# A change to a kernel

A Trainium2 kernel in raw Bass. Each change is traced through the code before it is run; then its result is given, and at the end why.

## The inputs

From the reference program:

~~~python
kernel_name = 'mk_gnn_resnorm_d4_gnn_r8_d339b7'
~~~

The reference program's inputs, by name, type and shape:

~~~text
x: float32 [6250, 128]
src: int32 [106250]
dst: int32 [106250]
edge_type_4: int32 [106250]
edge_weight1: float32 [106250, 1]
node_type_3: int32 [6250]
L0_gnn_W: float32 [128, 128]
L0_gnn_W_self: float32 [128, 128]
L0_gnn_a_in: float32 [4, 64]
L0_gnn_a_out: float32 [4, 64]
L0_gnn_bias: float32 [128]
L0_gnn_ln_gamma: float32 [128]
L0_gnn_ln_beta: float32 [128]
L1_gnn_W_in: float32 [3, 128, 128]
L1_gnn_b_in: float32 [3, 128]
L1_gnn_Wk: float32 [2, 3, 128, 128]
L1_gnn_bk: float32 [2, 3, 128]
L1_gnn_Wq: float32 [2, 3, 128, 128]
L1_gnn_bq: float32 [2, 3, 128]
L1_gnn_Wv: float32 [2, 3, 128, 128]
L1_gnn_bv: float32 [2, 3, 128]
L1_gnn_Wa: float32 [2, 3, 128, 128]
L1_gnn_ba: float32 [2, 3, 128]
L1_gnn_a_rel: float32 [2, 4, 4, 32, 32]
L1_gnn_m_rel: float32 [2, 4, 4, 32, 32]
L1_gnn_mu: float32 [2, 4, 4]
L1_gnn_skip: float32 [2, 3]
L2_gnn_W: float32 [128, 128]
L2_gnn_b: float32 [128]
L3_gnn_edge_w: float32 [1, 128]
L3_gnn_edge_b: float32 [128]
L3_gnn_w1: float32 [128, 128]
L3_gnn_b1: float32 [128]
L3_gnn_w2: float32 [128, 128]
L3_gnn_b2: float32 [128]
L3_gnn_res_w: float32 [128, 128]
L3_gnn_res_b: float32 [128]
L3_gnn_eps: float32 [1]
L3_gnn_gamma: float32 [128]
L3_gnn_beta: float32 [128]
~~~

## The kernel

This version passes the check below. Parts that the changes do not touch are left out, as marked.

~~~python
from contextlib import ExitStack
import concourse.bass as bass
from concourse import mybir
P = 128
N = 6250
E = 106250
D = 128
H = 4
HD = D // H
R = 4
T = 3
NB = -(-N // P)
NP = NB * P
EC = -(-E // (P * 16)) * 16
NT = 880
assert (P * EC + NB * (P - 1)) // P <= NT and P * EC >= E
NTP = 896
TB = NTP // 32
CH = 8
NI = NT // CH // 2
EI = EC // CH // 2
BIG = 1.0e30
RW = 4
# ... lines 24 to 31 left out
ds = bass.ds
# ... lines 33 to 70 left out
def old(c, by=2):
# ... lines 72 to 104 left out
def load_inputs(nc, g, a):
    with Space(nc, "ld") as s:
        loaded, made, chain, cast = s.sem("loaded"), s.sem("made"), s.sem("chain"), s.sem("cast")
        keys = s.sb("keys", [P, 3, EC], I32)
        types = s.sb("types", [P, NB], I32)
        lo = s.sb("lo", [P, EC], I32)
        hi = s.sb("hi", [P, EC], I32)
        full = E // EC
        block = s.block()
        @block.sync
        def _(sp):
# ... lines 116 to 118 left out
            for k, src in enumerate((a.src, a.dst, a.edge_type)):
                sp.dma_start(keys[0:full, k, :], src[0:full * EC].rearrange("(p c) -> p c", c=EC)).then_inc(loaded, 16)
                sp.dma_start(keys[full:full + 1, k, 0:E - full * EC],
                             src[full * EC:E].rearrange("(p c) -> p c", p=1)).then_inc(loaded, 16)
            w = a.edge_weight.rearrange("e o -> (e o)")
            sp.dma_start(g.EW[0:full, :], w[0:full * EC].rearrange("(p c) -> p c", c=EC)).then_inc(loaded, 16)
            sp.dma_start(g.EW[full:full + 1, 0:E - full * EC],
                         w[full * EC:E].rearrange("(p c) -> p c", p=1)).then_inc(loaded, 16)
# ... lines 127 to 240 left out
                      skip_group_check=True).then_inc(counted, 1)
            pe.wait_ge(chain, 1)
            pe.matmul(pt[:, 0:NB], g.ones[:, :], g.CNT[:, k, :], start=True, stop=True).then_inc(summed, 1)
            pe.matmul(pu[:, 0:NB], g.before[:, :], g.CNT[:, k, :], start=True, stop=True).then_inc(summed, 1)
            pe.wait_ge(summed, 3)
            for q in (0, 1):
                pe.matmul(pn[:, q, 0:HT], g.ones[0:NB, :], full[:, q * HT:(q + 1) * HT],
                          start=True, stop=True).then_inc(summed, 1)
def place_edges(nc, g, k, slots, tag):
    with Space(nc, tag) as s:
        staged, hot_lo, hot_hi, turned, copied_b = (s.sem(x) for x in ("staged", "hot_lo", "hot_hi", "turned", "copied_b"))
        copied_f, equal, kept, tally = s.sem("copied_f"), s.sem("equal"), s.sem("kept"), s.sem("tally")
        tallied, carried, seen_ok, found = s.sem("tallied"), s.sem("carried"), s.sem("seen_ok"), s.sem("found")
        picked, ranked, index_ok, small = s.sem("picked"), s.sem("ranked"), s.sem("index_ok"), s.sem("small")
        sent = [s.sem(f"sent{q}") for q in range(4)]
        cleared, reset_ok, zeroed = s.sem("cleared"), s.sem("reset_ok"), s.sem("zeroed")
        dig = s.sb("dig", [P, 2, CH, 2])
        rec = s.sb("rec", [P, 2, CH, RW])
        olo = s.sb("olo", [P, 2, CH, P], BF16)
        ohi = s.sb("ohi", [P, 2, CH, NB], BF16)
        otb = s.sb("otb", [P, 2, CH, P], BF16)
        otf = s.sb("otf", [P, 2, CH, P])
        bm = s.sb("bm", [P, 2, CH, P], BF16)
        before = s.sb("before", [P, CH, P])
        reset = s.sb("reset", [P, NB, CH + 1])
        seq = s.sb("seq", [P, 2, NB, CH + 1])
        seen = s.sb("seen", [P, 2, NB, CH + 1])
        hits = s.sb("hits", [P, 2, CH, NB])
        pos = s.sb("pos", [P, 2, CH])
        posi = s.sb("posi", [P, 2, 3, CH], I32)
        idx = s.sb("idx", [P, 2, CH], U32)
        zrow = s.sb("zrow", [P, NT * RW])
        pt = s.ps("pt", [P, 1, CH, P], BF16)
        pe_q = s.ps("pe_q", [P, CH, P])
        pd = s.ps("pd", [P, 2, 512])
        pr = s.ps("pr", [P, 2, 512])
        waited = s.sem("waited")
        block = s.block()
        @block.sync
        def _(sp):
            sp.wait_ge(zeroed, 1)
            for q in range(4):
                sp.dma_start(slots[q].rearrange("(p c) w -> p (c w)", p=P), zrow[:, :]).then_inc(cleared, 16)
            sp.wait_ge(cleared, 64)
        @block.vector
        def _(v):
            v.memset(zrow[:, :], 0.0).then_inc(zeroed, 1)
            v.memset(reset[:, :, :], 1.0).then_inc(reset_ok, 1)
            v.wait_ge(reset_ok, 1)
            v.memset(reset[:, :, 0:1], 0.0)
            for j in range(CH):
                v.tensor_copy(before[:, j, :], g.before[:, :])
            v.tensor_copy(seen[:, 1, :, CH], g.START[:, k, :]).then_inc(seen_ok, 1)
            def stage(c, i, b):
                move(v, dig[:, b, :, :], g.DIG[:, k, ds(c * CH, CH), :]).then_inc(staged, 1)
            def low_digits(c, i, b):
                v.wait_ge(staged, c + 1)
                if old(c):
                    v.wait_ge(tally, c - 1)
                compare(v, olo[:, b, :, :], g.iota_b[:, :], dig[:, b, :, 0:1]).then_inc(hot_lo, 1)
            def high_digits(c, i, b):
                if old(c):
                    v.wait_ge(found, c - 1)
                compare(v, ohi[:, b, :, :], g.iota_b[:, 0:NB], dig[:, b, :, 1:2]).then_inc(hot_hi, 1)
            def keep_earlier(c, i, b):
                v.wait_ge(equal, c + 1)
                v.tensor_tensor(bm[:, b, :, :], pe_q[:, :, :], before[:, :, :], ALU.mult).then_inc(kept, 1)
            def count_up(c, i, b):
                v.wait_ge(seen_ok, c + 1)
                v.tensor_copy(seq[:, b, :, 0], seen[:, 1 - b, :, CH])
                v.wait_ge(tally, c + 1)
                v.tensor_copy(seq[:, b, :, 1:CH + 1],
                              pd[:, b, 0:CH * NB].rearrange("p (j h) -> p h j", j=CH)).then_inc(carried, 1)
                v.wait_ge(carried, c + 1)
                v.tensor_tensor_scan(seen[:, b, :, :].rearrange("p h j -> p (h j)"),
                                     reset[:, :, :].rearrange("p h j -> p (h j)"),
                                     seq[:, b, :, :].rearrange("p h j -> p (h j)"), 0.0,
                                     ALU.mult, ALU.add).then_inc(seen_ok, 1)
            def finish(c, i, b):
                v.wait_ge(found, c + 1)
                v.tensor_tensor(hits[:, b, :, :], pr[:, b, 0:CH * NB].rearrange("p (j h) -> p j h", j=CH),
                                ohi[:, b, :, :], ALU.mult).then_inc(picked, 1)
                if old(c):
                    for q in range(4):
                        v.wait_ge(sent[q], (c - 1) * (CH // 4 * 16))
                move(v, rec[:, b, :, 0], g.NODE[:, 1 - k, ds(c * CH, CH)])
                v.wait_ge(picked, c + 1)
                v.tensor_reduce(pos[:, b, :], hits[:, b, :, :], AX.X, ALU.add).then_inc(ranked, 1)
                v.tensor_scalar(rec[:, b, :, 1], g.DIG[:, k, ds(c * CH, CH), 0], 1.0, None, ALU.add)
                v.wait_ge(ranked, c + 1)
                v.tensor_copy(posi[:, b, 0, :], pos[:, b, :]).then_inc(small, 1)
                move(v, rec[:, b, :, 2], g.ET[:, ds(c * CH, CH)])
                v.wait_ge(small, c * 2 + 1)
                v.tensor_scalar(posi[:, b, 1, :], posi[:, b, 0, :], P - 1, None, ALU.bitwise_and)
                v.tensor_scalar(posi[:, b, 2, :], posi[:, b, 0, :], 7, None, ALU.arith_shift_right).then_inc(small, 1)
                move(v, rec[:, b, :, 3], g.EW[:, ds(c * CH, CH)])
                v.wait_ge(small, c * 2 + 2)
                v.scalar_tensor_tensor(out=idx[:, b, :], in0=posi[:, b, 1, :], scalar=float(NT),
                                       in1=posi[:, b, 2, :], op0=ALU.mult, op1=ALU.add).then_inc(index_ok, 1)
            pipeline(v, 2 * EI, (low_digits, 1), (keep_earlier, 0), (finish, -1), (high_digits, 1), (count_up, 0), (stage, 2))
        @block.tensor
        def _(pe):
            def turn(c, i, b):
                pe.wait_ge(hot_lo, c + 1)
                if old(c, 1):
                    pe.wait_ge(copied_f, c)
                    pe.wait_ge(copied_b, c)
                for j in range(CH):
                    last = pe.transpose(pt[:, 0, j, :], olo[:, b, j, :], g.ident_b[:, :])
                last.then_inc(turned, 1)
            def count(c, i, b):
                pe.wait_ge(hot_hi, c + 1)
                if old(c):
                    pe.wait_ge(carried, c - 1)
                for j in range(CH):
                    last = pe.matmul(pd[:, b, j * NB:(j + 1) * NB], olo[:, b, j, :], ohi[:, b, j, :],
                                     start=True, stop=True)
                last.then_inc(tally, 1)
            def equal_digits(c, i, b):
                pe.wait_ge(copied_b, c + 1)
                if old(c, 1):
                    pe.wait_ge(kept, c)
                for j in range(CH):
                    last = pe.matmul(pe_q[:, j, :], otb[:, b, j, :], otb[:, b, j, :], start=True, stop=True)
                last.then_inc(equal, 1)
            def find(c, i, b):
                pe.wait_ge(copied_f, c + 1)
                pe.wait_ge(kept, c + 1)
                pe.wait_ge(seen_ok, c + 2)
                if old(c):
                    pe.wait_ge(picked, c - 1)
                for j in range(CH):
                    pe.matmul(pr[:, b, j * NB:(j + 1) * NB], otf[:, b, j, :], seen[:, b, :, j],
                              start=True, stop=False)
                    last = pe.matmul(pr[:, b, j * NB:(j + 1) * NB], bm[:, b, j, :], ohi[:, b, j, :],
                                     start=False, stop=True)
                last.then_inc(found, 1)
            pipeline(pe, 2 * EI, (turn, 1), (equal_digits, 1), (count, 1), (find, 0))
        @block.scalar
        def _(act):
            def chunk(c, i, b, first):
                act.wait_ge(turned, c + 1)
                if not first:
                    act.wait_ge(found, c - 1)
                act.activation(otb[:, b, :, :], pt[:, 0, :, :], ACT.Copy).then_inc(copied_b, 1)
                act.activation(otf[:, b, :, :], pt[:, 0, :, :], ACT.Copy).then_inc(copied_f, 1)
            pairs(act, EI, chunk)
        @block.gpsimd
        def _(pool):
            pool.wait_ge(cleared, 64)
            passed = Passed(pool, waited)
            def chunk(c, i, b, first):
# ... lines 393 to 402 stand in the diff
                pool.wait_ge(sent[q], EC // 4 * 16)
def slot_tables(nc, g, k, slots, flags, tag):
    with Space(nc, tag) as s:
        loaded, chain, turned, back, out = s.sem("loaded"), s.sem("chain"), s.sem("turned"), s.sem("back"), s.sem("out")
        copied = s.sem("copied")
        part = [s.sb(f"part{q}", [P, NTP * RW]) for q in range(4)]
        xl = s.sb("xl", [P, TB * P])
        fl = s.sb("fl", [P, TB, P])
        pt = s.ps("pt", [P, 2, 512])
        block = s.block()
        local4 = part[1]
        lastx = part[2][:, :].rearrange("p (t e) -> p t e", e=P)
        @block.sync
        def _(sp):
            for q in range(4):
                sp.dma_start(part[q][:, 0:NT * RW], slots[q].rearrange("(p c) w -> p (c w)", p=P)).then_inc(loaded, 16)
            sp.wait_ge(chain, 9)
            sp.dma_start(flags, fl[:, :, :].rearrange("p t e -> p (t e)")).then_inc(out, 16)
            sp.wait_ge(loaded, 64)
            sp.wait_ge(out, 16)
        @block.vector
        def _(v):
            link = Chain(v, chain)
            v.wait_ge(loaded, 64)
            w = NT * RW
            v.tensor_tensor(part[0][:, 0:w], part[0][:, 0:w], part[1][:, 0:w], ALU.add)
            link(v.tensor_tensor(part[2][:, 0:w], part[2][:, 0:w], part[3][:, 0:w], ALU.add))
            link(v.tensor_tensor(part[0][:, 0:w], part[0][:, 0:w], part[2][:, 0:w], ALU.add))
            r = part[0][:, 0:w].rearrange("p (t w) -> p t w", w=RW)
            v.tensor_copy(g.OTHER[:, k, 0:NT], r[:, :, 0])
            v.memset(g.LOCAL[:, k, NT:NTP], -1.0)
            link(v.tensor_scalar(g.LOCAL[:, k, 0:NT], r[:, :, 1], -1.0, None, ALU.add))
            if k == 1:
                v.scalar_tensor_tensor(out=g.KVROW[:, 0:NT], in0=r[:, :, 0], scalar=float(R), in1=r[:, :, 2],
                                       op0=ALU.mult, op1=ALU.add)
                link(v.tensor_copy(g.WEIGHT[:, 0:NT], r[:, :, 3]))
            else:
                link(v.memset(fl[:, :, 0:1], 0.0))
            link(v.tensor_copy(local4[:, :].rearrange("p (t h) -> p t h", h=H),
                               cols3(g.LOCAL[:, k, :]).to_broadcast([P, NTP, H])))
            v.wait_ge(copied, TB // 4)
            x3 = xl[:, :].rearrange("p (t e) -> p t e", e=P)
            v.tensor_tensor(fl[:, :, 1:P], x3[:, :, 1:P], x3[:, :, 0:P - 1], ALU.not_equal)
            v.memset(lastx[:, :, P - 1:P], 1.0)
            link(v.memset(fl[:, :, 0:1], 1.0))
            link(v.tensor_copy(lastx[:, :, 0:P - 1], fl[:, :, 1:P]))
            link(v.scalar_tensor_tensor(out=part[2][:, :], in0=xl[:, :], scalar=1.0, in1=part[2][:, :],
                                        op0=ALU.add, op1=ALU.mult))
            v.tensor_scalar(part[2][:, :], part[2][:, :], -1.0, None, ALU.add).then_inc(back, 1)
            v.wait_ge(back, 1)
            link(v.tensor_scalar(fl[:, :, :], fl[:, :, :], -BIG, None, ALU.mult))
            assert link.n == 9
            for m in range(TB // 4):
                v.wait_ge(back, 2 + m)
                o = pt[:, m % 2, :].rearrange("p (t h) -> p t h", h=H)
                v.tensor_copy(g.LAST[:, k, m * P:(m + 1) * P], o[:, :, 0]).then_inc(copied, 1)
        @block.scalar
        def _(act):
            for m in range(TB // 4):
                act.wait_ge(turned, m + 1)
                act.activation(xl[:, m * 512:(m + 1) * 512], pt[:, m % 2, :], ACT.Copy).then_inc(copied, 1)
        @block.tensor
        def _(pe):
            pe.wait_ge(chain, 5)
            for m in range(TB // 4):
                if m >= 2:
                    pe.wait_ge(copied, m - 1)
                for q in range(4):
                    last = pe.transpose(pt[:, m % 2, q * P:(q + 1) * P], local4[:, (4 * m + q) * P:(4 * m + q + 1) * P],
                                        g.ident[:, :])
                last.then_inc(turned, 1)
            pe.wait_ge(back, 1)
            for m in range(TB // 4):
                pe.wait_ge(copied, TB // 4 if m < 2 else TB // 4 + m - 1)
                for q in range(4):
                    last = pe.transpose(pt[:, m % 2, q * P:(q + 1) * P], part[2][:, (4 * m + q) * P:(4 * m + q + 1) * P],
                                        g.ident[:, :])
                last.then_inc(back, 1)
def edge_logits(nc, g, k, table, width, rowidx, node, nw, score, voff, stash, tag):
    with Space(nc, tag) as s:
        index_ok, gathered = s.sem("index_ok"), [s.sem(f"gathered{b}") for b in (0, 1)]
        stored = [s.sem(f"stored{b}") for b in (0, 1)]
        staged, hot, turned, copied, spread = (s.sem(x) for x in ("staged", "hot", "turned", "copied", "spread"))
        raw, kinked, logit = s.sem("raw"), s.sem("kinked"), s.sem("logit")
        G = s.sb("G", [P, 2, CH, width])
        idx = s.sb("idx", [P, 2, CH], U32)
# ... lines 489 to 502 left out
        def _(pool):
            passed = Passed(pool, waited)
            def chunk(c, i, b, first):
# ... lines 506 to 510 left out
                for j in range(CH):
                    pool.indirect_dma_start(
                        out=G[:, b, j, :], out_offset=None, in_=table,
                        in_offset=bass.IndirectOffsetOnAxis(ap=idx[:, b, j:j + 1], axis=0)).then_inc(gathered[b], 16)
# ... lines 515 to 525 left out
        def _(act):
            def index(c, i, b):
                if old(c):
                    act.wait_ge(gathered[b], i * (16 * CH))
                act.activation(idx[:, b, :], rowidx[:, ds(c * CH, CH)], ACT.Copy).then_inc(index_ok, 1)
# ... lines 531 to 802 left out
def plain_sums(nc, g, table, weight, tag):
    w = D + 2 if weight else D
    with Space(nc, tag) as s:
# ... lines 806 to 808 left out
        idx = s.sb("idx", [P, 2, CH], U32)
# ... lines 810 to 816 left out
        def _(pool):
            passed = Passed(pool, waited)
            def chunk(c, i, b, first):
# ... lines 820 to 823 left out
                for j in range(CH):
                    pool.indirect_dma_start(
                        out=G[:, b, j, 0:D], out_offset=None, in_=table,
                        in_offset=bass.IndirectOffsetOnAxis(ap=idx[:, b, j:j + 1], axis=0)).then_inc(gathered[b], 16)
            pairs(pool, NI, chunk)
        @block.scalar
        def _(act):
            def chunk(c, i, b, first):
                if not first:
                    act.wait_ge(gathered[b], i * (16 * CH))
                act.activation(idx[:, b, :], g.OTHER[:, k, ds(c * CH, CH)], ACT.Copy).then_inc(index_ok, 1)
# ... lines 835 to 1190 left out
def attention_mean(v, link, g, eps, rec, dst):
    link(v.tensor_scalar(rec, g.ACC[:, :, D:D + H], eps, None, ALU.add))
    link(v.reciprocal(rec, rec))
    for h in range(H):
        last = v.tensor_tensor(dst[:, :, h * HD:(h + 1) * HD], g.ACC[:, :, h * HD:(h + 1) * HD],
                               rec[:, :, h:h + 1].to_broadcast([P, NB, HD]), ALU.mult)
    link(last)
def add_direction(nc, g, tag):
    with Space(nc, tag) as s:
        rec = s.sb("rec", [P, NB, H])
        sq = s.sb("sq", [P, NB, D])
        def body(v, link, fn):
            attention_mean(v, link, g, 1e-8, rec[:, :, :], sq)
# ... lines 1204 to 1220 left out
def gelu_mean(nc, g, tag):
    c = 0.7978845608028654
    with Space(nc, tag) as s:
        rec = s.sb("rec", [P, NB, H])
        sq = s.sb("sq", [P, NB, D])
        def body(v, link, fn):
            x = g.ACC[:, :, 0:D]
            attention_mean(v, link, g, 1e-16, rec[:, :, :], g.ACC)
# ... lines 1229 to 1501 left out
class Args:
    pass
def gnn_kernel(nc, a, out):
    g = Args()
    with ExitStack() as ctx:
# ... lines 1507 to 1526 left out
        slots = [[dram(f"slots{k}{q}", (P * NT, RW)) for q in range(4)] for k in (0, 1)]
# ... lines 1528 to 1533 left out
        with ExitStack() as sort:
# ... lines 1535 to 1539 left out
            g.NODE = sbs("NODE", [P, 2, EC])
            g.DIG = sbs("DIG", [P, 2, EC, 2])
            g.ET = sbs("ET", [P, EC])
            g.EW = sbs("EW", [P, EC])
            g.BIN = sbs("BIN", [P, 2, NT])
            load_inputs(nc, g, a)
            for k in (0, 1):
                count_keys(nc, g, k, f"cnt{k}")
                place_edges(nc, g, k, slots[k], f"plc{k}")
        for k in (0, 1):
            slot_tables(nc, g, k, slots[k], flags[k], f"tab{k}")
# ... lines 1551 to 1627 left out
~~~

## The check

Each version is built for the chip and then run in the instruction-level simulator with its race detector on. The run must end, and the outputs must be finite and agree with the reference within bounds. A version can fail by a data race, a semaphore race, a deadlock, NaN or inf, wrong values, a read of memory that it has not written, or a refusal by the build. The simulator fills memory that was never written with NaN and refuses most reads of bytes that still belong to an earlier tile.

## Change 1, to the kernel above

~~~diff
--- before.py
+++ after.py
@@ -393,10 +393,10 @@
                 pool.wait_ge(index_ok, c + 1)
                 for j in range(CH):
                     q = j % 4
-                    pool.wait_ge(sent[q], (c * 2 + j // 4) * 16)
+                    pass
                     passed()
                     pool.indirect_dma_start(
-                        out=slots[q], out_offset=bass.IndirectOffsetOnAxis(ap=idx[:, b, j:j + 1], axis=0),
+                        out=slots[0], out_offset=bass.IndirectOffsetOnAxis(ap=idx[:, b, j:j + 1], axis=0),
                         in_=rec[:, b, j, :], in_offset=None).then_inc(sent[q], 16)
             pairs(pool, EI, chunk)
             for q in range(4):
~~~

### Trace

1. The diff has one hunk, in the gpsimd `chunk` of `place_edges`.
   - `pool.wait_ge(sent[q], (c * 2 + j // 4) * 16)` becomes `pass`. It touches the semaphores `sent[0..3]`.
   - The scatter destination `slots[q]` becomes `slots[0]`. It touches the four DRAM tables of `P * NT` = 112640 rows by `RW` = 4 words. The source `rec[:, b, j, :]`, the index `idx[:, b, j:j + 1]` and the increment on `sent[q]` are unchanged.

2. What the removed wait did. CH = 8 and q = j % 4, so each chunk issues two scatters per q.
   - Chunk 0: j = 0 waited for `sent[0]` >= 0 and j = 4 for >= 16.
   - Chunk 1: j = 0 waited for >= 32 and j = 4 for >= 48.
   - Last chunk: EC = 52 * 16 = 832 and EI = 52, so c = 103. The waits were 206 * 16 = 3296 and 3312. The final total is 208 * 16 = 3328, which equals `EC // 4 * 16`.
   
   Each scatter into `slots[q]` therefore began only after the previous one into that table had fully landed. At most one was in flight per table and per semaphore.

3. Are the values still right with three tables empty? `sp.dma_start(slots[q]..., zrow[:, :])` zeroes all four, and `pool.wait_ge(cleared, 64)` precedes every scatter. `slot_tables` adds `part[0]` to `part[3]`, so a sum with all records in table 0 is arithmetically the same if every edge has its own row. The bound `(P * EC + NB * (P - 1)) // P <= NT` is 112719 // 128 = 880 <= 880, which suits a distinct rank for every padded edge. The key padding itself is in left-out lines. No wrong value follows from the destination by itself.

4. Does the index stay in bounds? The index is (pos & 127) * 880 + (pos >> 7), and all four tables have the same shape. The largest row is 127 * 880 + 879 = 112639, the last row of table 0. The operand remains legal.

5. What orders two scatters into table 0 now? In chunk 0, j = 0 through 7 all satisfy the same `pool.wait_ge(index_ok, c + 1)`. Between them stand `pass` and `passed()`. The body of `Passed` is left out, but it is built from `pool` and `waited`, and its call receives neither a `sent` semaphore nor a DMA. On the printed lines no completion of j = 0 is awaited before j = 1 is issued.

6. Could the queue order close this? The Trainium skill, on DMA, states that two DMAs through one engine are not ordered in their writes, that nothing orders DMAs across the 16 engines, and that the completion semaphore is the ordering available. Pool issue order therefore gives no ordering of these writes.

7. Could distinct rows make the overlap harmless? A record is 4 * 4 = 16 bytes. The DMA specification gives 512 bytes as the minimum for line rate and says that below it the engine does read-modify-write. Neighbouring ranks 128 apart land in adjacent 16-byte rows, so on a chip disjoint rows may be weak protection. Moreover the destination is chosen by data: the access pattern names all of `slots[0]`, and the printed program holds no static proof of disjointness. The former four tables with a full wait per table match a treatment of each scatter as a write to its whole table. Whether the detector compares rows or the whole table is not printed.

8. What of the semaphore counts? Vector's `finish` waits `sent[q]` >= (c - 1) * 32 before refilling `rec`. At c = 2 it needs 32. With no wait on Pool, chunk 0's two scatters and chunk 1's two can be in flight on `sent[0]` together, able to give up to 64. Partial increments from chunk 1 can help to reach 32 while a chunk 0 share is outstanding. The skill describes exactly this hazard for two DMAs sharing a semaphore. It would also undo the protection of `rec[:, 0]`, and of `idx[:, 0]`, whose write follows in `finish`.

9. Can it hang? Increments are unchanged, so the final `pool.wait_ge(sent[q], EC // 4 * 16)` is still reached at 3328. Fewer waits add no cycle.

10. Ranking. The unordered writes to `slots[0]` arise at the second scatter of chunk 0. The ambiguous `sent` wait matters first at c = 2, and it is the main rival if rows are compared exactly. The forecast is a data race on the DRAM table, with a semaphore race second.

Verdict before the run: it fails with a data race (chance of passing: 5 in 100).

### Result

The version failed with a semaphore race.

~~~text
SemaphoreRace: DVE (I-443) waits for semaphore $117 plc0_sent0 >= 32, which can be met by Pool (I-1058) (incremented it to 16), Pool (I-1074) (incremented it to 32) and also by Pool (I-1091) (incremented it to 48), Pool (I-1107) (incremented it to 64): on hardware the wait may pass after either.
~~~

## Trying a fix

Step 8 found it: DVE I-443 is `finish` at c = 2 waiting for `plc0_sent0` >= 32; Pool I-1058 and I-1074 are chunk 0's scatters, I-1091 and I-1107 chunk 1's. `pass` is the fault. One shared table needs each scatter to await its predecessor.

~~~diff
--- before.py
+++ after.py
@@ -394,5 +394,5 @@
                 for j in range(CH):
                     q = j % 4
-                    pass
+                    pool.wait_ge(sent[(j - 1) % 4], (c * 2 + (j + 3) // 4) * 16)
                     passed()
                     pool.indirect_dma_start(
~~~

Scatter j = 1 awaits `sent[0]` >= 16, j = 5 awaits 32, and j = 0 of chunk 1 awaits `sent[3]` >= 32. Chunk 1's increments therefore follow all those that `finish` counts, and writes to `slots[0]` never overlap. Totals stay at 3328 and no cycle appears. The remaining risks are a shared row among padded edges, which rests on left-out lines, and a longer serial run. Chance of passing: 88 in 100.

The patched version passed the check.

The run confirms that the patched version passes; it was not run on a chip. The patch cures the fault but adds more order than needed. It keeps `slots[0]`, but it puts back a wait before every scatter and gives up all overlap among scatters, of which the kernel before the change allowed four in flight. "One shared table needs each scatter to await its predecessor" was not shown: the message names no table race, and restoring the old wait line would already order the counts. That weaker patch was not run. The padded-edge risk was a guess at left-out lines.

## Why change 1 failed

A wait for a count of equal DMA increments, like the 16s on `sent[q]`, is safe only if each increment that it does not count is ordered after the wait or after the increments that it counts. The message names the increments that break this rule: chunk 1's, which the wait for 32 does not count. The Trainium skill's DMA page agrees about two DMAs in flight on one semaphore. Before the change, Pool's per-scatter wait on `sent[q]` gave that order. A chip could be harmed too, since `rec` could be overwritten under a running scatter (not run).

The trace in hindsight. Step 10 ranked wrongly: "The forecast is a data race on the DRAM table, with a semaphore race second." Step 8 had the real fault with correct counts, needing only the printed waits. Step 7 had admitted that the table race depended on whether the detector "compares rows or the whole table", and still the forecast rested on it.

Step 7 also inferred from the four tables that each scatter counts as a write to its whole table; that was never checked. Step 3 had already considered a distinct row per edge, which goes against a real overlap. The failing run reported the semaphore and no race on the table. The patched version puts all scatters in one order, so its pass does not show how the detector treats overlapping scatters into `slots[0]`. Whether read-modify-write of adjacent 16-byte rows matters on a chip is not settled either.

Step 8 could have been made firm by noting that `finish` of chunk 1 signals `index_ok` 2 before the wait in `finish` for c = 2, so that wait does not hold chunk 1 back.

To carry over. When a wait between DMAs sharing a semaphore is removed, list every increment that can be issued before the count reaches each remaining wait's threshold; any that the threshold does not count must be ordered after the wait or after the increments that it does count. Rank that count above a suspicion that depends on how the detector treats indirect rows.
